# A change to a kernel

A Trainium2 kernel in raw Bass. Each change is traced through the code before it is run; then its result is given, and at the end why.

## The inputs

From the reference program:

~~~python
kernel_name = 'mk_xattn_ffn_d2_seqx_r4_0efcf5'
~~~

The reference program's inputs, by name, type and shape:

~~~text
x: float32 [4, 1024, 256]
ctx_512: float32 [4, 77, 128]
L0_xattn_Wq: float32 [256, 256]
L0_xattn_bq: float32 [256]
L0_xattn_Wk: float32 [128, 256]
L0_xattn_bk: float32 [256]
L0_xattn_Wv: float32 [128, 256]
L0_xattn_bv: float32 [256]
L0_xattn_Wo: float32 [256, 256]
L0_xattn_bo: float32 [256]
L0_ffn_wg: float32 [256, 8]
L0_ffn_w1: float32 [8, 256, 512]
L0_ffn_w3: float32 [8, 256, 512]
L0_ffn_w2: float32 [8, 512, 256]
L1_xattn_Wq: float32 [256, 256]
L1_xattn_Wkv: float32 [512, 128]
L1_xattn_Wo: float32 [256, 256]
L1_ffn_router_W: float32 [256, 15]
L1_ffn_router_b: float32 [15]
L1_ffn_sW1: float32 [256, 256]
L1_ffn_sb1: float32 [256]
L1_ffn_sW2: float32 [256, 256]
L1_ffn_sb2: float32 [256]
L1_ffn_eW1: float32 [15, 256, 256]
L1_ffn_eb1: float32 [15, 256]
L1_ffn_eW2: float32 [15, 256, 256]
L1_ffn_eb2: float32 [15, 256]
~~~

## The kernel

This version passes the check below. Parts that the changes do not touch are left out, as marked.

~~~python
from contextlib import ExitStack
from dataclasses import dataclass
from typing import Callable
import concourse.bass as bass
from concourse import mybir
ALU = mybir.AluOpType
ACT = mybir.ActivationFunctionType
F32 = mybir.dt.float32
F32R = mybir.dt.float32r
I32 = mybir.dt.int32
AX_X = mybir.AxisListType.X
P = 128
BATCH, SEQ, D = 4, 1024, 256
TOK = BATCH * SEQ
NT = TOK // P
GT = 4
GN = GT * P
NG = TOK // GN
GB = SEQ // GN
DC = D // P
KV, CTX = 77, 128
H, DH = 16, 16
HC = H // DC
# ... lines 24 to 33 left out
class Signal:
    def __init__(self, sem, events, by=1, after=None):
        self.sem, self.by, self.n = sem, by, 0
        self.events = list(events)
        start = after.last if after else 0
# ... lines 39 to 60 left out
def build(nc, A, out):
    ctx = ExitStack()
    def signal(name, events, by=1, after=None):
        sem = after.sem if after else ctx.enter_context(nc.semaphore("s_" + name))
        return Signal(sem, events, by, after)
    def landing(name, events, after=None):
        return signal(name, events, 16, after)
    def sb(stack, name, shape, dt=F32):
        return stack.enter_context(nc.sbuf_tensor(name, shape, dt))
# ... lines 70 to 75 left out
    with ctx:
        bank = [ctx.enter_context(nc.psum_tensor(f"bank{i}", [P, BANK], F32)) for i in range(8)]
# ... lines 78 to 80 left out
        head, pair = sb(ctx, "head", [P, HC]), sb(ctx, "pair", [P, 2])
# ... lines 82 to 91 left out
        PHASES = ("attn0", "gate", "swiglu", "attn1", "router")
        phase_end = ctx.enter_context(nc.semaphore("s_phase_end"))
        ln_stats = signal("ln_stats", grid(3, NG, 2 * GT))
        ln_var = signal("ln_var", grid(3, NG))
        ln_rstd = signal("ln_rstd", grid(3, NG))
        ln_out = []
        for q in range(4):
            ln_out.append(signal(f"ln_out{q}", grid(range(1 - q % 2, NG), GT), after=ln_out[q - 2] if q > 1 else None))
        ln_first = signal("ln_first", grid((0, 2), GT))
# ... lines 101 to 114 left out
        def ln_root(pool, q, g, t):
            rstd, b = t[2], g % 2
            pool.wait_ge(*ln_var(q, g))
            pool.tensor_tensor(rstd[:, b, 1, :], rstd[:, b, 0, :], neg_half[:, :], ALU.pow).then_inc(
                *ln_rstd.inc(q, g))
        def ln_apply(dve, q, g, t, xn, js, first=False):
            mv, rstd, b = t[1], t[2], g % 2
            dve.wait_ge(*ln_rstd(q, g))
            for j in js:
                dve.tensor_scalar(xn[:, j, :], x_sb[:, g * GT + j, :], mv[:, b, j, 0:1], rstd[:, b, 1, j:j + 1],
                                  ALU.subtract, ALU.mult).then_inc(
                    *(ln_first.inc(q, j) if first else ln_out[q].inc(g, j)))
        def end_of(eng, name):
            eng.drain().then_inc(phase_end, 1)
# ... lines 129 to 135 stand in the diff
        NPAIR, NCK = H // 2, H // 2 + DC
        REST = 2 * KV - P
        WIDTH = [32 * (j or 3) + REST for j in range(4)]
        START = [sum(WIDTH[j + 1:]) for j in range(4)]
        VAT = (0, 4, 5, 6)
        RING, VW = 17, DH + 1
        MASKS = ("ones", "pair1", "head_from", "head_to", "mask1", "mask_a", "mask_b", "rest1", "rest_from", "rest_to")
# ... lines 143 to 154 left out
        a_kaug_hi, a_kaug_lo = signal("a_kaug_hi", grid(2, DC, 4)), signal("a_kaug_lo", grid(2, DC, 4, 2))
        a_kaug_hi2, a_kaug_one = landing("a_kaug_hi2", grid(2)), signal("a_kaug_one", grid(2, BATCH))
        a_kleft = signal("a_kleft", grid(2, 4))
        a_v_p, a_v, a_vp = signal("a_v_p", grid(2, BATCH)), signal("a_v", grid(2, BATCH, 2)), signal(
# ... lines 159 to 165 left out
        a_max_p, a_nmax = signal("a_max_p", grid(2, NG, 4 * GT)), signal("a_nmax", grid(2, NG, 4 * GT))
        a_nmaxT_p, a_nmaxT = signal("a_nmaxT_p", grid(2, NG)), signal("a_nmaxT", grid(2, NG))
        a_s_p, a_prob = signal("a_s_p", grid(2, NG * NCK)), signal("a_prob", grid(2, NG * NCK))
        a_pv_p, a_recip, a_on = (signal("a_" + k, grid(2, NG, GT)) for k in ("pv_p", "recip", "on"))
        a_oT_p, a_oT_hi, a_oT_lo = (signal("a_oT_" + k, grid(2, NG, DC)) for k in ("p", "hi", "lo"))
        a_y_p, a_y, a_x = (signal("a_" + k, grid(2, NG, 2)) for k in ("y_p", "y", "x"))
        a_yb = signal("a_yb", grid(NG, 2))
# ... lines 173 to 178 stand in the diff
            with st:
                n = f"a{L}_"
                ln = ln_tiles(st, n)
                kaug = sb(st, n + "kaug", [P, NPAIR, BATCH, 2, KV], F32R)
                kleft = sb(st, n + "kleft", [P, DC, BATCH, sum(WIDTH)], F32R)
                kblk = [sb(st, n + f"kblk{i}", [P, DC, HC, KV], F32R) for i in range(2)]
                k_hi = sb(st, n + "k_hi", [P, DC, BATCH * KV], F32R)
# ... lines 186 to 196 left out
                q_hi, q_lo = sb(st, n + "q_hi", [P, DC, GN], F32R), sb(st, n + "q_lo", [P, DC, GN], F32R)
# ... lines 198 to 205 left out
            stage_q = late[:, 2 * D:4 * D].rearrange("p (c n) -> p c n", c=DC)
            stage_o = late[:, 4 * D:6 * D].rearrange("p (c n) -> p c n", c=DC)
            ctx_sb = late[0:KV, 6 * D:6 * D + BATCH * CTX].rearrange("p (b c) -> p b c", b=BATCH)
            ctxT = late[:, 8 * D:8 * D + BATCH * 2 * KV].rearrange("p (b i s) -> p b i s", b=BATCH, i=2)
            ctxl = late[:, 11 * D:11 * D + BATCH * P].rearrange("p (b s) -> p b s", b=BATCH)
            k_lo = oT_lo[:].rearrange("p c n -> p (c n)")[:, 0:DC * BATCH * KV].rearrange("p (c n) -> p c n", c=DC)
# ... lines 212 to 231 stand in the diff
                        m = matmul3(e, bank[1 - m_][:, :], wq_hi[:, c, ws], wq_lo[:, c, ws], xT_hi[:, c, :],
                                    xT_lo[:, c, :], c == 0, c == DC - 1)
                    m.then_inc(*a_q_p.inc(L, g, m_))
                def top(g, i):
                    m_, j, half = i // (2 * GT), i // 2 % GT, i % 2
                    b = g // GB
                    if i == 0:
                        e.wait_ge(*(a_kblk(L, b, DC - 1) if b else a_kblk0(L, DC - 1)))
# ... lines 240 to 258 stand in the diff
                    m.then_inc(*a_nmaxT_p.inc(L, g))
                def score(g, s):
                    k, b = g * NCK + s, g // GB
                    half = s // 5
                    u = (g * DC + half) % 3
                    w = bank[4 + k % 2]
# ... lines 265 to 278 left out
                        if k == 4:
                            e.wait_ge(*a_kleft(L, 3))
                        for j in (3, 2, 1, 0):
                            m = e.matmul(w[0:WIDTH[j], :], kleft[rows_, half, b, START[j]:START[j] + WIDTH[j]],
                                         qaug[u][rows_, j, :], start=(j == 3), stop=(j == 0))
                    m.then_inc(*a_s_p.inc(L, k))
# ... lines 285 to 292 stand in the diff
                def values(g, i):
                    j, half, r = i // NCK, i % NCK // 5, i % 5
                    w, b, ts = bank[6 + j % 2], g // GB, slice(j * P, (j + 1) * P)
                    if i % NCK == 0:
                        if j >= 2:
                            e.wait_ge(*a_on(L, g, j - 2))
                        elif g > 0:
# ... lines 300 to 319 left out
                def out_turn(g, c):
                    e.wait_ge(*a_on(L, g, GT - 1))
                    if g + 2 < NG:
                        e.wait_ge(*a_nmax(L, g + 2, 4 * GT - 2 + c))
                    elif g > 0:
# ... lines 325 to 330 left out
                def back(g, k):
# ... lines 332 to 339 left out
                    elif k == 12:
# ... lines 341 to 349 left out
                for b in range(BATCH):
                    m = e.transpose(bank[2][:, b * KV:(b + 1) * KV], ctx_sb[:, b, :], ident[0:KV, 0:KV])
                m.then_inc(*a_ctxT_p.inc(L))
                e.wait_ge(*a_in["wk"](L))
                e.wait_ge(*a_ctxT(L, 1))
                for m_ in range(DC):
                    e.matmul(bank[4 + m_][:, 0:BATCH * KV].rearrange("p (b s) -> p b s", b=BATCH),
                             wk[:, m_ * P:(m_ + 1) * P], ctxT[:, :, 0, :], start=True, stop=True).then_inc(
                        *a_k_p.inc(L, m_))
                for c in range(DC):
# ... lines 360 to 375 stand in the diff
                            route.pe_logits(e, g - 3, i // 2 - 2)
                        if g + 1 < NG:
                            top(g + 1, i)
# ... lines 379 to 385 stand in the diff
                            for k in range(at, at + 4):
                                back(g - 2, k)
                        if routed(g - 3):
                            if i == 2:
                                e.wait_ge(*(a_q_lo(L, g + 1, 1) if g + 1 < NG else a_nmaxT(L, NG - 1)))
                                route.pe_turn(e, g - 3, 0)
                            elif i == 4:
# ... lines 393 to 405 stand in the diff
                            out_turn(g - 1, c)
# ... lines 407 to 417 stand in the diff
                end_of(e, phase)
            def act(e):
                def apply(g, js):
                    e.wait_ge(*a_shift(g))
                    e.wait_ge(*a_xT_p(L, g - 1, DC - 1))
                    for j in js:
                        e.activation(xn[:, j, :], x_sb[:, g * GT + j, :], ACT.Identity, bias=shift[:, g % 2, j:j + 1],
                                     scale=ln[2][:, g % 2, 1, j:j + 1]).then_inc(*ln_out[q_ln].inc(g, j))
                def turned(g, c):
                    e.wait_ge(*a_xT_p(L, g, c))
                    if g > 0:
                        e.wait_ge(*a_q_p(L, g - 1, DC - 1))
                    e.activation(xT_hi[:, c, :], bank[c][:, :], ACT.Copy).then_inc(*a_xT_hi.inc(L, g, c))
                def query(g, m_):
                    e.wait_ge(*a_q_p(L, g, m_))
                    if g == 0 and biased:
                        e.wait_ge(*a_bias["bq"]())
                    if g > 0:
                        e.wait_ge(*a_qaug[((g - 1) * DC + m_) % 3](L, g - 1, m_, 11))
                        e.wait_ge(*a_max_p(L, g - 1, 4 * GT - 1))
                    e.activation(q_hi[:, m_, :], bank[1 - m_][:, :], ACT.Identity, bias=qb[:, m_:m_ + 1]).then_inc(
                        *a_q_hi.inc(L, g, m_))
# ... lines 440 to 462 left out
                ctxT_p = bank[2][:, 0:BATCH * KV].rearrange("p (b i s) -> p b i s", b=BATCH, i=1)
                e.wait_ge(*a_ctxT_p(L))
                e.activation(ctxT[:, :, :, :], ctxT_p.broadcast_to([P, BATCH, 2, KV]), ACT.Copy).then_inc(
                    *a_ctxT.inc(L, 0))
                e.wait_ge(*a_blank(L, "ctxl"))
                e.activation(ctxl.rearrange("p b (j s) -> p b j s", j=4)[:, :, :, 0:REST],
                             ctxT_p[:, :, :, KV - REST:].broadcast_to([P, BATCH, 4, REST]), ACT.Copy).then_inc(
# ... lines 470 to 476 left out
                for m_ in range(DC):
                    e.wait_ge(*a_k_p(L, m_))
                    e.activation(k_hi[:, m_, :], bank[4 + m_][:, 0:BATCH * KV], ACT.Identity,
# ... lines 480 to 482 left out
                def one_hot(b):
                    e.activation(kaug[96:96 + H, :, b, :, :],
                                 ident[96:96 + H, 96:96 + H].rearrange("p (r i o) -> p r i o", i=2, o=1).broadcast_to(
                                     [H, NPAIR, 2, KV]), ACT.Copy).then_inc(*a_kaug_one.inc(L, b))
# ... lines 487 to 494 left out
                for c in range(DC):
                    turned(0, c)
# ... lines 497 to 500 left out
                key_low(0, 1)
                for m_ in range(DC):
                    query(0, m_)
                for m_ in range(DC):
                    for r in range(4):
                        if (m_, r) not in ((0, 0), (0, 1)):
# ... lines 507 to 517 stand in the diff
                                apply(g + 2, (0, 1))
                            if g > 1:
# ... lines 520 to 526 stand in the diff
                                apply(g + 2, (2, 3))
                            if routed(g - 3):
                                route.act_turned(e, g - 3, 1)
                        if s == 1 and g > 1:
                            back(g - 2, 1)
                        if s == 2 and routed(g - 3):
                            route.act_exponent(e, g - 3)
                        if s in (2, 3) and g + 2 < NG:
                            turned(g + 2, s - 2)
                        if s == 5 and routed(g - 3):
                            route.act_behind(e, g - 3)
                        if s in (6, 8) and g + 2 < NG:
                            query(g + 2, s // 8)
# ... lines 540 to 546 left out
                end_of(e, phase)
            def dve(e):
                def turned(g, c):
                    e.wait_ge(*a_xT_hi(L, g, c))
                    e.tensor_tensor(xT_lo[:, c, :], bank[c][:, :], f(xT_hi[:, c, :]), ALU.subtract).then_inc(
                        *a_xT_lo.inc(L, g, c))
                def query(g, m_):
                    e.wait_ge(*a_q_hi(L, g, m_))
                    e.scalar_tensor_tensor(out=q_lo[:, m_, :], in0=bank[1 - m_][:, :], scalar=qb[:, m_:m_ + 1],
                                           in1=f(q_hi[:, m_, :]), op0=ALU.add, op1=ALU.subtract).then_inc(
                        *a_q_lo.inc(L, g, m_))
                def top(g, i):
                    m_, j, half = i // (2 * GT), i // 2 % GT, i % 2
                    h0 = m_ * HC + half * HC // 2
                    e.wait_ge(*a_max_p(L, g, i))
# ... lines 562 to 568 stand in the diff
                    if g > 0:
                        for m_ in range(DC):
                            e.wait_ge(*a_qmax[((g - 1) * DC + m_) % 3](L, g - 1, m_))
                    e.tensor_copy(nmaxT[:, :], bank[0][0:H, :]).then_inc(*a_nmaxT.inc(L, g))
                def make_values(b):
                    e.wait_ge(*a_v_p(L, b))
                    if b == 0 and biased:
# ... lines 576 to 578 left out
                    for i in range(2):
                        if biased:
                            e.tensor_tensor(vt[:, 2 * (b % 2) + i, :], bank[6 + i][:, 0:D], bvb[:], ALU.add).then_inc(
                                *a_v.inc(L, b, i))
                        else:
                            e.tensor_copy(vt[:, 2 * (b % 2) + i, :], bank[6 + i][:, 0:D]).then_inc(*a_v.inc(L, b, i))
# ... lines 585 to 602 left out
                def norm(g, part):
                    if part == 0:
                        e.wait_ge(*x_io[g]("load" if L == 0 else "reload"))
                        if g >= 3:
                            e.wait_ge(*ln_out[q_ln](g - 2, GT - 1))
                    ln_sums(e, q_ln, g, ln, range(2 * part, 2 * part + 2))
                    if part == 1:
                        ln_variance(e, q_ln, g, ln)
                        if L == 1 and g >= 3:
                            e.tensor_scalar(neg[:, g % 2, :], ln[1][:, g % 2, :, 0], -1.0, None, ALU.mult).then_inc(
                                *a_neg.inc(g))
                if not biased:
                    e.memset(qb[:], 0.0).then_inc(*a_nobias.inc("qb"))
                if L == 0:
                    e.wait_ge(*a_mask("rest_to"))
                    e.tensor_reduce(pair[:], head[:].rearrange("p (a i) -> p i a", i=2), AX_X, ALU.add).then_inc(
                        *a_pair.inc())
                for part in range(2):
                    norm(0, part)
                e.wait_ge(*a_wq_hi(L))
                e.tensor_tensor(wq_lo[:], stage_q, f(wq_hi[:]), ALU.subtract).then_inc(*a_wq_lo.inc(L))
                ln_apply(e, q_ln, 0, ln, xn, range(GT), first=True)
# ... lines 625 to 628 left out
                for m_ in range(DC):
                    e.wait_ge(*a_k_hi(L, m_))
                    e.scalar_tensor_tensor(out=k_lo[:, m_, :], in0=bank[4 + m_][:, 0:BATCH * KV],
                                           scalar=qb[:, DC + m_:DC + m_ + 1], in1=f(k_hi[:, m_, :]), op0=ALU.add,
                                           op1=ALU.subtract).then_inc(*a_k_lo.inc(L, m_))
                for c in range(DC):
                    turned(0, c)
                for m_ in range(DC):
                    e.tensor_tensor(
                        kblk[0][:, m_, :, :],
                        f(k_hi[:, m_, 0:KV]).rearrange("p (o s) -> p o s", o=1).broadcast_to([P, HC, KV]),
                        head[:].rearrange("p (h o) -> p h o", o=1).broadcast_to([P, HC, KV]),
                        ALU.mult).then_inc(*a_kblk0.inc(L, m_))
                for part in range(2):
                    norm(1, part)
                if biased:
# ... lines 645 to 660 stand in the diff
                        if g > 0 and i % 4 == 0 and i > 0:
                            normalise(g - 1, i // 4 - 1)
                        elif g == 0 and i % 4 == 3:
                            make_values(i // 4)
                        if g + 3 < NG and i in (1, 2):
                            norm(g + 3, i - 1)
                        if routed(g - 3):
                            if i == 6:
                                route.dve_logit(e, g - 3)
                            elif i == 9:
                                route.dve_sum(e, g - 3)
                                route.dve_top(e, g - 3, (0,))
                            elif i in (10, 11):
                                route.dve_top(e, g - 3, (i - 9,))
                            elif i == 13:
                                route.dve_top(e, g - 3, (3,))
                                route.dve_number(e, g - 3)
                            elif i == 14:
                                route.dve_count(e, g - 3)
                        if g + 2 < NG and i in (10, 11):
                            turned(g + 2, i - 10)
# ... lines 682 to 686 left out
                    if g + 1 < NG:
                        top_turned(g + 1)
                    if g + 2 < NG:
                        query(g + 2, 0)
# ... lines 691 to 697 left out
                    if g + 2 < NG:
                        query(g + 2, 1)
                end_of(e, phase)
            def pool(e):
                def normed(g):
                    ln_root(e, q_ln, g, ln)
                    if g > 0:
                        e.wait_ge(*a_xT_p(L, g - 1, DC - 1))
                    ln_apply(e, q_ln, g, ln, xn, range(GT))
                def scaled(g):
                    ln_root(e, q_ln, g, ln)
                    e.wait_ge(*ln_rstd(q_ln, g))
# ... lines 710 to 712 left out
                def key_block(b):
# ... lines 714 to 717 left out
                    for m_ in range(DC):
                        e.tensor_tensor(
                            kblk[b % 2][:, m_, :, :],
                            f(k_hi[:, m_, b * KV:(b + 1) * KV]).rearrange("p (o s) -> p o s", o=1).broadcast_to(
                                [P, HC, KV]),
                            head[:].rearrange("p (h o) -> p h o", o=1).broadcast_to([P, HC, KV]),
                            ALU.mult).then_inc(*a_kblk.inc(L, b, m_))
                def make_values(b):
                    dup = vt[:, 2 * (b % 2), :].rearrange("p (c r i d) -> p c r i d", r=4, i=2, d=DH)
                    left = vt[:, 2 * (b % 2) + 1, :].rearrange("p (c r i d) -> p c r i d", r=4, i=2, d=DH)
                    e.wait_ge(*a_v(L, b, 1))
# ... lines 729 to 743 left out
                if L == 0:
# ... lines 745 to 747 left out
                    e.affine_select(out=head[:], in_=head[:], compare_op=ALU.is_ge, fill=0.0, base=0,
                                    pattern=[[-DH, HC]], channel_multiplier=1).then_inc(*a_mask.inc("head_from"))
                    e.wait_ge(*a_mask("head_from"))
                    e.affine_select(out=head[:], in_=head[:], compare_op=ALU.is_ge, fill=0.0, base=DH - 1,
                                    pattern=[[DH, HC]], channel_multiplier=-1).then_inc(*a_mask.inc("head_to"))
                    e.memset(mask[:], 1.0).then_inc(*a_mask.inc("mask1"))
                    e.wait_ge(*a_mask("mask1"))
                    e.affine_select(out=mask[:, 0:1], in_=mask[:, 0:1], compare_op=ALU.is_ge, fill=0.0, base=KV - 1,
                                    pattern=[[0, 1]], channel_multiplier=-1).then_inc(*a_mask.inc("mask_a"))
                    e.affine_select(out=mask[:, 1:2], in_=mask[:, 1:2], compare_op=ALU.is_ge, fill=0.0, base=-KV,
# ... lines 758 to 760 left out
                    e.affine_select(out=rest[:], in_=rest[:], compare_op=ALU.is_ge, fill=0.0, base=0,
                                    pattern=[[-32, 4]], channel_multiplier=1).then_inc(*a_mask.inc("rest_from"))
                    e.wait_ge(*a_mask("rest_from"))
                    e.affine_select(out=rest[:], in_=rest[:], compare_op=ALU.is_ge, fill=0.0, base=REST - 1,
                                    pattern=[[32, 4]], channel_multiplier=-1).then_inc(*a_mask.inc("rest_to"))
                    e.wait_ge(*a_mask("rest_to"))
# ... lines 767 to 772 stand in the diff
                    ln_root(e, q_ln, 0, ln)
                if L == 0:
                    e.wait_ge(*a_pair())
                for m_ in range(DC):
                    e.wait_ge(*a_k_hi(L, m_))
# ... lines 778 to 784 stand in the diff
                                [32, 2, BATCH, KV]),
                            pair[q, :].rearrange("p (i o u) -> p i o u", o=1, u=1).broadcast_to([32, 2, BATCH, KV]),
                            ALU.mult).then_inc(*a_kaug_hi.inc(L, m_, r))
                e.wait_ge(*a_kaug_hi(L, DC - 1, 3))
                normed(1)
                e.wait_ge(*a_blank(L, "vl"))
# ... lines 791 to 801 left out
                for j in range(4):
                    e.tensor_copy(kleft[0:96 + H, :, :, START[j] + 32 * j:START[j] + 32 * j + REST],
                                  f(kaug[0:96 + H, :, :, 1, KV - REST:].rearrange("p (c r) b s -> p c r b s", r=4)[
# ... lines 805 to 826 left out
                def send(g, r, at):
                    for i in at:
                        if r + 1 < NG:
                            e.wait_ge(*a_nmax(L, r + 1, 5 * i // 4))
                        elif i > 1:
# ... lines 832 to 856 left out
                if L == 0:
                    end_of(e, phase)
                else:
                    after(e, phase)
            def sp(e):
                def load_x(g):
                    ts = slice(g * GT, (g + 1) * GT)
                    if L == 0:
                        e.dma_start(x_sb[:, ts, :], x_in[:, ts, :]).then_inc(*x_io[g].inc("load"))
                    else:
                        e.dma_start(x_sb[:, ts, :], rows(acc_d)[:, ts, :]).then_inc(*x_io[g].inc("reload"))
                def augment(g, m_):
# ... lines 869 to 873 left out
                    for r in range(4):
                        for i, (at, src) in enumerate(((0, q_hi), (32, q_hi), (64, q_lo))):
                            e.dma_start(f(qaug[u][at:at + 32, r, :]), f(src[32 * r:32 * r + 32, m_, :])).then_inc(
                                *a_qaug[u].inc(L, g, m_, 3 * r + i))
                def augment_max(g):
                    e.wait_ge(*a_nmaxT(L, g))
                    for m_ in range(DC):
                        u = (g * DC + m_) % 3
# ... lines 882 to 893 stand in the diff
                    e.dma_start(qb[:, DC:2 * DC], A["L0_xattn_bk"]).then_inc(*a_bias["bk"].inc())
                load_x(1)
                load_x(2)
                e.dma_start(wv, wv_d).then_inc(*a_in["wv"].inc(L))
                e.dma_start(stage_o, wo_d.rearrange("(c p) n -> p c n", p=P)).then_inc(*a_in["wo"].inc(L))
                if biased:
# ... lines 900 to 903 left out
                for g in range(3, NG):
                    load_x(g)
# ... lines 906 to 910 left out
                e.wait_ge(*a_kaug_hi(L, DC - 1, 3))
# ... lines 912 to 922 left out
                end_of(e, phase)
# ... lines 924 to 937 left out
        g_sel_p = signal("g_sel_p", [("turn",)] + grid(("count",), BITS)
                         + [("tot",), ("tot2",), ("score",), ("slot",)])
        def expert_choice(phase, score, slot, stage, wts):
# ... lines 941 to 963 left out
            def pe(e):
                def turn(g):
                    e.wait_ge(*ln_out[1](g, GT - 1))
                    for c in range(DC):
                        i = 2 * g + c
                        if i >= 3:
                            e.wait_ge(*g_xT((i - 3) // 2, (i - 3) % 2))
                        for j in range(GT):
                            m = e.transpose(bank[i % 3][:, j * P:(j + 1) * P],
                                            xn[:, g * GT + j, c * P:(c + 1) * P], ident[:, :])
                        m.then_inc(*g_xT_p.inc(g, c))
# ... lines 975 to 984 left out
                for g in range(NG):
                    turn(g)
# ... lines 987 to 993 left out
                m.then_inc(*g_sel_p.inc("turn"))
# ... lines 995 to 1009 left out
                end_of(e, phase)
            def act(e):
# ... lines 1012 to 1024 left out
                end_of(e, phase)
            def dve(e):
                def norm(g, part):
                    if part == 0:
                        ln_sums(e, 1, g, ln, range(GT))
                        ln_variance(e, 1, g, ln)
                    else:
                        ln_apply(e, 1, g, ln, xn[:, g * GT:(g + 1) * GT, :], range(GT))
                norm(0, 0)
                for g in range(NG):
                    if g + 1 < NG:
                        norm(g + 1, 0)
                    norm(g, 1)
                lgv = logits[:, 0:NT * E0].rearrange("p (t e) -> p t e", e=E0)
                e.wait_ge(*g_logit_p(NG - 1, GT - 1))
                e.tensor_reduce(red[:, 0, :], lgv, AX_X, ALU.max).then_inc(*g_soft.inc("max"))
# ... lines 1041 to 1043 left out
                e.tensor_reduce(red[:, 1, :], lg[:], AX_X, ALU.add).then_inc(*g_soft.inc("sum"))
# ... lines 1045 to 1051 left out
                e.wait_ge(*g_sel_p("turn"))
# ... lines 1053 to 1107 left out
                end_of(e, phase)
            def pool(e):
# ... lines 1110 to 1125 left out
                end_of(e, phase)
            def sp(e):
# ... lines 1128 to 1133 left out
                for g in range(NG):
                    ts = slice(g * GT, (g + 1) * GT)
                    e.wait_ge(*ln_out[1](g, GT - 1))
                    e.dma_start(rows(xn_d)[:, ts, :], xn[:, ts, :]).then_inc(*g_xn.inc(g))
                end_of(e, phase)
# ... lines 1139 to 1150 left out
        s_gather = [landing(f"s_gather{i}", grid(range(i, NB0, 3), GT)) for i in range(3)]
        s_stage = [landing(f"s_stage{k}", grid(E0)) for k in range(3)]
        s_w_hi, s_w_lo = signal("s_w_hi", grid(E0, 3)), signal("s_w_lo", grid(E0, 3))
        s_xs = signal("s_xs", grid(NB0, GT))
        s_xT_p, s_xT_hi, s_xT_lo = (signal("s_xT_" + k, grid(NB0, DC)) for k in ("p", "hi", "lo"))
        s_h_p = signal("s_h_p", grid(NB0, HCH, 2))
        s_silu, s_h32, s_h_hi, s_h_lo = (signal("s_" + k, grid(NB0, HCH)) for k in ("silu", "h32", "h_hi", "h_lo"))
        s_y_p, s_y = signal("s_y_p", grid(NB0, GT)), signal("s_y", grid(NB0, GT))
# ... lines 1159 to 1168 left out
        def experts_swiglu(phase, st, score, slot, stage, wts):
# ... lines 1170 to 1199 left out
            def piece(i, s):
                return [i // NBE * HCH + s] if i < NB0 and i % NBE == 0 else []
            def pe(e):
# ... lines 1203 to 1215 left out
                def turn(i, c):
                    if i > 0:
                        e.wait_ge(*s_xT_lo(i - 1, c))
                    e.wait_ge(*s_xs(i, GT - 1))
                    for j in range(GT):
                        m = e.transpose(bank[c][:, j * P:(j + 1) * P], xs[:, j, c * P:(c + 1) * P], ident[:, :])
                    m.then_inc(*s_xT_p.inc(i, c))
# ... lines 1223 to 1236 left out
                def output(i, j):
# ... lines 1238 to 1242 left out
                    elif i > 0:
# ... lines 1244 to 1253 left out
                for c in range(DC):
                    turn(0, c)
                for i in range(NB0 + 1):
                    for s in range(HCH):
                        if s in (1, 2) and i + 1 < NB0:
                            turn(i + 1, s - 1)
                        if i < NB0:
# ... lines 1261 to 1263 left out
                        for x, at in listing(i, s):
                            if 2 <= at < 6:
                                list_part(x, (at - 2) * LT)
                            elif at == 7:
                                list_turn(x)
                end_of(e, phase)
            def act(e):
# ... lines 1271 to 1285 left out
                def turned(i, c):
                    e.wait_ge(*s_xT_p(i, c))
                    if i >= 2:
                        e.wait_ge(*s_h_p(i - 2, HCH - 1, 1))
                    e.activation(xT[i % 2][0][:, c, :], bank[c][:, :], ACT.Copy).then_inc(*s_xT_hi.inc(i, c))
                def hidden(i, m_):
# ... lines 1292 to 1296 left out
                    if m_ == 0 and i + 1 < NB0:
# ... lines 1298 to 1302 left out
                def output(i, j):
                    e.wait_ge(*s_y_p(i, j))
                    if i >= 2:
                        e.wait_ge(*y0_added[i % 2](i - 2, GT - 1))
# ... lines 1307 to 1313 left out
                for c in range(DC):
                    turned(0, c)
                for i in range(NB0 + 1):
                    for s in range(HCH):
                        if s in (1, 2) and i + 1 < NB0:
                            turned(i + 1, s - 1)
                        if i < NB0:
# ... lines 1321 to 1327 left out
                end_of(e, phase)
            def dve(e):
# ... lines 1330 to 1363 left out
                def list_step(x, at):
                    if at == 0:
                        list_payload(x)
                    elif at < 5:
                        list_rows(x, (at - 1) * LT)
                    elif at == 6:
                        list_copy(x)
                    elif at == 7:
# ... lines 1372 to 1376 left out
                def turned(i, c):
                    e.wait_ge(*s_xT_hi(i, c))
                    e.tensor_tensor(xT[i % 2][1][:, c, :], bank[c][:, :], f(xT[i % 2][0][:, c, :]),
                                    ALU.subtract).then_inc(*s_xT_lo.inc(i, c))
# ... lines 1381 to 1405 left out
                for c in range(DC):
                    turned(0, c)
                for i in range(NB0 + 1):
                    for s in range(HCH):
                        if s in (1, 2) and i + 1 < NB0:
                            turned(i + 1, s - 1)
                        if i < NB0:
# ... lines 1413 to 1419 left out
                end_of(e, phase)
            def pool(e):
# ... lines 1422 to 1434 left out
                def scatter(i):
# ... lines 1436 to 1439 left out
                    if half == 0 and x > 0:
                        for k in (i - 2, i - 1):
                            e.wait_ge(*y0_added[k % 2](k, GT - 1))
                    for j in range(GT):
                        at = half * GT + j
                        e.wait_ge(*s_y(i, j))
                        e.indirect_dma_start(
                            out=acc_d, out_offset=bass.IndirectOffsetOnAxis(ap=ids[:, x, at:at + 1], axis=0),
                            in_=y_sb[i % 2][:, j, :], in_offset=None, compute_op=ALU.add).then_inc(
                            *y0_added[i % 2].inc(i, j))
# ... lines 1450 to 1452 left out
                       allow_small_or_imprecise_dtypes=True).then_inc(*s_iota.inc("tok"))
                gather(0)
                gather(1)
                for i in range(NB0 + 1):
                    if i + 2 < NB0:
                        gather(i + 2)
                    if i > 1:
                        scatter(i - 2)
                scatter(NB0 - 1)
                end_of(e, phase)
            def sp(e):
                def fetch(k):
                    x, half = divmod(k, 2)
                    src = A[f"L1_ffn_eW{half + 1}"][x] if x < E1 else A[f"L1_ffn_sW{half + 1}"]
                    e.dma_start(raw[k % 2][:], src.rearrange("(c p) n -> p c n", p=P)).then_inc(*p_raw[k % 2].inc(k))
                def store(k):
                    e.wait_ge(*p_lo(k))
                    for i, half in enumerate((half_hi, half_lo)):
                        e.dma_start(f(split_d[i][:, k * 2 * D:(k + 1) * 2 * D]),
# ... lines 1472 to 1485 left out
                end_of(e, phase)
# ... lines 1487 to 1516 left out
        class Route:
            def __init__(self, st, rstd, shift):
                n = "rt_"
                self.rstd, self.shift = rstd, shift
                self.logits = bank[2][:, HC // 2 * KV:HC // 2 * KV + GT * E1]
# ... lines 1522 to 1537 left out
            def pe_turn(self, e, g, half):
                w = bank[0]
                e.wait_ge(*ln_out[3](g, GT - 1))
                if half:
                    e.wait_ge(*r_x32(g, 0))
                elif g > 0:
# ... lines 1544 to 1549 left out
            def pe_logits(self, e, g, half):
# ... lines 1551 to 1553 left out
                elif half == 0:
# ... lines 1555 to 1572 left out
            def act_apply(self, e, g):
# ... lines 1574 to 1576 left out
                for j in range(GT):
                    t = g * GT + j
                    e.activation(self.rec[ROW_AT[g]][:, j, 0:D], x_sb[:, t, :], ACT.Identity, bias=self.shift[:, t:t + 1],
                                 scale=self.rstd[:, t:t + 1]).then_inc(*ln_out[3].inc(g, j))
# ... lines 1581 to 1611 left out
            def dve_logit(self, e, g):
# ... lines 1613 to 1620 left out
                e.tensor_reduce(red[:, 0, :], pr[:], AX_X, ALU.max).then_inc(*r_top.inc(g, "max"))
                e.wait_ge(*r_top(g, "max"))
                e.tensor_tensor(pr[:], pr[:], self.over_e(red[:, 0, :]), ALU.subtract).then_inc(*r_top.inc(g, "diff"))
            def dve_sum(self, e, g):
                e.wait_ge(*r_exp(g))
                e.tensor_reduce(self.red[:, 1, :], self.pr[:], AX_X, ALU.add).then_inc(*r_top.inc(g, "sum"))
# ... lines 1627 to 1650 left out
            def dve_count(self, e, g):
                count = self.count
                e.wait_ge(*r_top(g, "chosen"))
                e.tensor_reduce(self.sel[:], self.chosen[:].rearrange("p t k e -> p t e k"), AX_X, ALU.add).then_inc(
# ... lines 1655 to 1666 left out
            def dve_place(self, e, g):
# ... lines 1668 to 1675 left out
                e.tensor_reduce(self.slot_f[:], self.chosen[:], AX_X, ALU.add).then_inc(*r_top.inc(g, "slot_f"))
# ... lines 1677 to 1717 left out
        def router(phase, keep, room, braw, blo, row_expert, row_n, blank, per, per_i, end_i):
# ... lines 1719 to 1722 left out
            def pe(e):
# ... lines 1724 to 1732 left out
                end_of(e, phase)
# ... lines 1734 to 1736 left out
            def act(e):
# ... lines 1738 to 1748 left out
                end_of(e, phase)
            def dve(e):
# ... lines 1751 to 1797 left out
                e.tensor_reduce(expert_f[:], past, AX_X, ALU.add).then_inc(*r_block.inc("expert"))
# ... lines 1799 to 1802 left out
                e.tensor_reduce(blkf[:, 0, :], past, AX_X, ALU.add).then_inc(*r_block.inc("row"))
# ... lines 1804 to 1815 left out
                end_of(e, phase)
            def pool(e):
# ... lines 1818 to 1830 left out
                after(e, phase)
            def sp(e):
# ... lines 1833 to 1853 left out
                end_of(e, phase)
            return Phase(pe, act, dve, pool, sp)
        b_load = [landing(f"b_load{i}", grid(range(i, NU, XG), CB), a) for i, a in enumerate(a_qmax + [g_xn])]
        b_xT_p, b_xT_hi, b_xT_lo = (signal("b_xT_" + k, grid(NU), after=a) for k, a in (
            ("p", s_xT_p), ("hi", s_xT_hi), ("lo", s_xT_lo)))
        b_h_p, b_h32 = signal("b_h_p", grid(NU), after=s_h_p), signal("b_h32", grid(NU), after=s_h32)
        b_hT_p, b_hT_hi, b_hT_lo = (signal("b_hT_" + k, grid(NU), after=a) for k, a in (
            ("p", s_silu), ("hi", s_h_hi), ("lo", s_h_lo)))
        b_id = signal("b_id", grid(NU, CB + 2), after=s_xs)
        b_y_p, b_y = signal("b_y_p", grid(NU), after=s_y_p), signal("b_y", grid(NU), after=s_y)
        b_stored = [landing(f"b_stored{i}", grid(range(i, NU, YB), CB), s_gather[i]) for i in range(YB)]
        f_xn = signal("f_xn", grid(NG), after=ln_out[3])
        f_xT_p = signal("f_xT_p", grid(NG, DC), after=r_xT_p)
        f_x_hi, f_x_lo = signal("f_x_hi", grid(NG, DC), after=r_x32), signal("f_x_lo", grid(NG, DC))
        f_h_p, f_h_hi, f_h_lo = (signal("f_" + k, grid(NG, N2)) for k in ("h_p", "h_hi", "h_lo"))
        f_y_p, f_sum = signal("f_y_p", grid(NG, 2)), signal("f_sum", grid(NG, 2 + TOP))
        class Shared:
# ... lines 1871 to 1873 left out
            def turn(self, e, g):
                e.wait_ge(*f_xn(g))
                for c in range(DC):
                    e.wait_ge(*(f_x_lo(g - 1, c) if g else b_xT_lo(NU - 1)))
                    for j in range(GT):
                        m = e.transpose(bank[c][:, j * P:(j + 1) * P], self.xn[:, j, c * P:(c + 1) * P], ident[:, :])
                    m.then_inc(*f_xT_p.inc(g, c))
# ... lines 1881 to 1899 left out
            def turned(self, e, g):
                for c in range(DC):
                    e.wait_ge(*f_xT_p(g, c))
                    e.activation(self.x[g % 2][0][c], bank[c][:, :], ACT.Copy).then_inc(*f_x_hi.inc(g, c))
# ... lines 1904 to 1930 left out
        def experts_relu(keep, xg, xT, h32, hT, y_sb, own, place, ids, xn):
# ... lines 1932 to 1936 left out
            def pe(e):
                expert = {}
                def turn(w, src):
                    for c in range(2):
                        for j in range(CB):
                            m = e.transpose(w[:, (c * CB + j) * P:(c * CB + j + 1) * P], src[:, j, c * P:(c + 1) * P],
                                            ident[:, :])
                    return m
# ... lines 1945 to 1958 left out
                def turn_x(i):
# ... lines 1960 to 1962 left out
                    turn(bank[i % 2], xg[i % XG]).then_inc(*b_xT_p.inc(i))
# ... lines 1964 to 1968 left out
                def turn_h(i):
# ... lines 1970 to 1972 left out
                    turn(bank[4 + i % 2], h32[i % 2]).then_inc(*b_hT_p.inc(i))
# ... lines 1974 to 1981 left out
                for s in range(-3, NU):
# ... lines 1983 to 1988 left out
                    if s == NU - 2:
                        first.turn(e, 0)
# ... lines 1991 to 1993 left out
            def act(e):
                for s in range(-3, NU):
# ... lines 1996 to 2016 left out
                    if s == NU - 2:
                        first.turned(e, 0)
# ... lines 2019 to 2029 left out
                    elif s == NU - 2:
                        first.apply(e, 1)
                first.act_hidden(e, 0)
            def dve(e):
# ... lines 2034 to 2036 left out
                def destination(i):
# ... lines 2038 to 2050 left out
                    e.tensor_reduce(to[:], own[:], AX_X, ALU.add).then_inc(*b_id.inc(i, CB))
# ... lines 2052 to 2090 left out
        def shared(keep, xn, x0, h0, results):
# ... lines 2092 to 2098 left out
            def pe(e):
# ... lines 2100 to 2113 left out
                steps.turn(e, 1)
                for g in range(NG):
                    if g + 1 < NG:
                        steps.hidden(e, g + 1)
                    if g + 2 < NG:
                        steps.turn(e, g + 2)
                    output(g)
            def act(e):
                steps.turned(e, 1)
                steps.apply(e, 2)
                for g in range(1, NG):
                    steps.act_hidden(e, g)
                    if g + 1 < NG:
                        steps.turned(e, g + 1)
# ... lines 2128 to 2165 left out
        with ExitStack() as st:
# ... lines 2167 to 2171 left out
            swiglu = experts_swiglu("swiglu", st, score, slot, stage, wts)
# ... lines 2173 to 2190 left out
        def _(eng):
            attn0.sp(eng)
            gate.sp(eng)
            swiglu.sp(eng)
# ... lines 2195 to 2199 left out
        def _(eng):
            attn0.pool(eng)
            gate.pool(eng)
            swiglu.pool(eng)
# ... lines 2204 to 2208 left out
        def _(eng):
            attn0.act(eng)
            gate.act(eng)
            swiglu.act(eng)
# ... lines 2213 to 2217 left out
        def _(eng):
            attn0.dve(eng)
            gate.dve(eng)
            swiglu.dve(eng)
# ... lines 2222 to 2226 left out
        def _(eng):
            attn0.pe(eng)
            gate.pe(eng)
            swiglu.pe(eng)
# ... lines 2231 to 2258 left out
~~~

## The check

Each version is built for the chip and then run in the instruction-level simulator with its race detector on. The run must end, and the outputs must be finite and agree with the reference within bounds. A version can fail by a data race, a semaphore race, a deadlock, NaN or inf, wrong values, a read of memory that it has not written, or a refusal by the build. The simulator fills memory that was never written with NaN and refuses most reads of bytes that still belong to an earlier tile.

## Change 1, to the kernel above

~~~diff
--- before.py
+++ after.py
@@ -129,7 +129,10 @@
             after(eng, name)
         def after(eng, name):
             at = PHASES.index(name)
-            eng.wait_ge(phase_end, 5 * (at + 1) - max(0, at - 2))
+            eng.wait_ge(phase_end, 5 * (at + 1) - max(0, at - 1))
+            if name == "swiglu":
+                eng.wait_ge(*y0_added[0](NB0 - 2, GT - 1))
+                eng.wait_ge(*y0_added[1](NB0 - 1, GT - 1))
         NBE = CAP // GN
         NB0 = E0 * NBE
         y0_added = [landing(f"y0_added{i}", grid(range(i, NB0, 2), GT)) for i in range(2)]
@@ -173,6 +176,8 @@
         a_neg, a_shift = (signal("a_" + k, grid(range(3, NG))) for k in ("neg", "shift"))
         def attention(L, phase, wq_d, wk_d, wv_d, wo_d, biased):
             q_ln = 2 * L
+            def top_bank(g, i):
+                return bank[(2, 3, 6, 7)[i % 4]] if g == 0 else bank[2 + i % 2]
             def routed(g):
                 return L == 1 and g >= 0
             st = ExitStack()
@@ -212,20 +217,20 @@
             vt = on
             def pe(e):
                 def turn(g, c):
-                    if g == 1 and c == 0:
-                        e.wait_ge(*a_nmaxT(L, 0))
                     if g > 0:
                         e.wait_ge(*a_q_lo(L, g - 1, 1 - c))
+                        e.wait_ge(*ln_out[q_ln](g, GT - 1))
                     if g >= 4 and c == 1:
                         e.wait_ge(*a_y(L, g - 4, 1))
-                    e.wait_ge(*(ln_out[q_ln](g, GT - 1) if g else ln_first(q_ln, GT - 1)))
                     for j in range(GT):
+                        if g == 0 and c == 0:
+                            e.wait_ge(*ln_first(q_ln, j))
                         m = e.transpose(bank[c][:, j * P:(j + 1) * P], xn[:, j, c * P:(c + 1) * P], ident[:, :])
                     m.then_inc(*a_xT_p.inc(L, g, c))
                 def query(g, m_):
                     e.wait_ge(*a_xT_lo(L, g, DC - 1))
                     e.wait_ge(*a_wq_lo(L))
-                    if m_ == 1 and g > 1:
+                    if m_ == 1 and g > 0:
                         e.wait_ge(*a_nmaxT(L, g - 1))
                     ws = slice(m_ * P, (m_ + 1) * P)
                     for c in range(DC):
@@ -240,19 +245,22 @@
                     e.wait_ge(*a_q_lo(L, g, m_))
                     if i == 8 and routed(g - 4):
                         e.wait_ge(*r_top(g - 4, "logit"))
+                    elif g == 0:
+                        if i >= 4:
+                            e.wait_ge(*a_nmax(L, 0, i - 4))
                     elif i >= 2:
                         e.wait_ge(*a_nmax(L, g, i - 2))
                     elif g >= 3:
                         e.wait_ge(*a_oT_lo(L, g - 3, i))
-                    elif g > 0:
+                    else:
                         e.wait_ge(*a_nmax(L, g - 1, 4 * GT - 2 + i))
                     hs = slice(half * HC // 2, (half + 1) * HC // 2)
-                    e.matmul(bank[2 + i % 2][:, 0:HC // 2 * KV], q_hi[:, m_, j * P:(j + 1) * P],
+                    e.matmul(top_bank(g, i)[:, 0:HC // 2 * KV], q_hi[:, m_, j * P:(j + 1) * P],
                              kblk[b % 2][:, m_, hs, :].rearrange("p h s -> p (h s)"), start=True,
                              stop=True).then_inc(*a_max_p.inc(L, g, i))
                 def top_turn(g):
                     e.wait_ge(*a_nmax(L, g, 4 * GT - 1))
-                    if 0 < g < NG - 1:
+                    if g < NG - 1:
                         e.wait_ge(*a_xT_lo(L, g + 1, 0))
                     for j in range(GT):
                         m = e.transpose(bank[0][0:H, j * P:(j + 1) * P], nmax[:, j, :], ident[:, :])
@@ -285,8 +293,7 @@
                 def make_values(b):
                     e.wait_ge(*a_in["wv"](L))
                     e.wait_ge(*a_ctxT(L, 1))
-                    if b > 0:
-                        e.wait_ge(*a_v(L, b - 1, 1))
+                    e.wait_ge(*(a_v(L, b - 1, 1) if b else a_nmax(L, 0, 4 * GT - 1)))
                     e.matmul(bank[6][:, 0:D], ctxT[:, b, :, :].rearrange("p i s -> p (i s)")[:, 0:P], wv, start=True,
                              stop=True)
                     e.matmul(bank[7][:, 0:D], ctxl[:, b, :], wv, start=True, stop=True).then_inc(*a_v_p.inc(L, b))
@@ -360,16 +367,9 @@
                     turn(0, c)
                 for m_ in range(DC):
                     query(0, m_)
-                for i in range(4 * GT):
-                    top(0, i)
-                top_turn(0)
-                for c in range(DC):
-                    turn(1, c)
-                for m_ in range(DC):
-                    query(1, m_)
-                for g in range(NG + 1):
+                for g in range(-1, NG + 1):
                     for i in range(4 * GT):
-                        if i in range(3, 14, 2) and g < NG:
+                        if i in range(3, 14, 2) and 0 <= g < NG:
                             score(g, i // 2 - 1)
                         if routed(g - 3) and i in (4, 6):
                             e.wait_ge(*(a_nmax(L, g + 1, i - 2) if g + 1 < NG else a_oT_lo(L, g - 2, 0)))
@@ -379,7 +379,7 @@
                         if g > 0:
                             for k in range(i * NCK * GT // (4 * GT), (i + 1) * NCK * GT // (4 * GT)):
                                 values(g - 1, k)
-                        elif i % 4 == 3:
+                        elif g == 0 and i % 4 == 3:
                             make_values(i // 4)
                         if g > 1 and i in (0, 1, 2, 4, 5, 6):
                             at = (0, 4, 8, 8, 12, 16, 20)[i]
@@ -393,13 +393,13 @@
                                 route.pe_turn(e, g - 3, 1)
                         if g + 2 < NG and i in (8, 9):
                             turn(g + 2, i - 8)
-                    if g < NG:
+                    if 0 <= g < NG:
                         score(g, 6)
                     if g + 2 < NG:
                         query(g + 2, 0)
                     if g + 1 < NG:
                         top_turn(g + 1)
-                    if g < NG:
+                    if 0 <= g < NG:
                         score(g, 7)
                     if g > 0:
                         for c in range(DC):
@@ -407,11 +407,11 @@
                     if routed(g - 3):
                         e.wait_ge(*a_on(L, g - 1, 2))
                         route.pe_ranks(e, g - 3)
-                    if g < NG:
+                    if 0 <= g < NG:
                         score(g, 8)
                     if g + 2 < NG:
                         query(g + 2, 1)
-                    if g < NG:
+                    if 0 <= g < NG:
                         score(g, 9)
                 for k in range(24):
                     back(NG - 1, k)
@@ -507,11 +507,7 @@
                             key_low(m_, r)
                 one_hot(2)
                 one_hot(3)
-                for c in range(DC):
-                    turned(1, c)
-                for m_ in range(DC):
-                    query(1, m_)
-                for g in range(NG + 1):
+                for g in range(-1, NG + 1):
                     for s in range(NCK):
                         if s == 0:
                             if L == 1 and 3 <= g + 2 < NG:
@@ -520,7 +516,7 @@
                                 back(g - 2, 0)
                             if routed(g - 3):
                                 route.act_turned(e, g - 3, 0)
-                        if g < NG:
+                        if 0 <= g < NG:
                             exp(g, s)
                         if s == 0:
                             if L == 1 and 3 <= g + 2 < NG:
@@ -562,7 +558,7 @@
                     if i == 0 and g > 0:
                         e.wait_ge(*a_nmaxT_p(L, g - 1))
                     e.tensor_reduce(nmax[:, j, h0:h0 + HC // 2],
-                                    bank[2 + i % 2][:, 0:HC // 2 * KV].rearrange("p (h s) -> p h s", s=KV), AX_X,
+                                    top_bank(g, i)[:, 0:HC // 2 * KV].rearrange("p (h s) -> p h s", s=KV), AX_X,
                                     ALU.max, negate=True).then_inc(*a_nmax.inc(L, g, i))
                 def top_turned(g):
                     e.wait_ge(*a_nmaxT_p(L, g))
@@ -645,16 +641,7 @@
                     e.wait_ge(*a_bias["bq"]())
                 for m_ in range(DC):
                     query(0, m_)
-                for i in range(4 * GT):
-                    top(0, i)
-                    if i in (8, 9):
-                        norm(2, i - 8)
-                top_turned(0)
-                for c in range(DC):
-                    turned(1, c)
-                for m_ in range(DC):
-                    query(1, m_)
-                for g in range(NG + 1):
+                for g in range(-1, NG + 1):
                     for i in range(4 * GT):
                         if g + 1 < NG:
                             top(g + 1, i)
@@ -767,6 +754,7 @@
                 e.memset(f(kleft[:]), 0.0).then_inc(*a_blank.inc(L, "kleft"))
                 if L == 1:
                     ln_root(e, q_ln, 0, ln)
+                    e.wait_ge(*ln_first(q_ln, GT - 1))
                 e.memset(vp[:], 0.0).then_inc(*a_blank.inc(L, "vp"))
                 e.memset(vl[:], 0.0).then_inc(*a_blank.inc(L, "vl"))
                 if L == 0:
@@ -778,7 +766,7 @@
                     for r in range(4):
                         q = slice(32 * r, 32 * r + 32)
                         i = 4 * m_ + r
-                        e.wait_ge(*(a_kaug_hi(L, (i - 1) // 4, (i - 1) % 4) if i else ln_rstd(q_ln, 0)))
+                        e.wait_ge(*(a_kaug_hi(L, (i - 1) // 4, (i - 1) % 4) if i else ln_first(q_ln, GT - 1)))
                         e.tensor_tensor(
                             kaug[0:32, m_ * 4 + r, :, :, :].rearrange("p b i s -> p i b s"),
                             f(k_hi[q, m_, :]).rearrange("p (o b s) -> p o b s", o=1, b=BATCH).broadcast_to(
@@ -882,12 +870,9 @@
                         e.dma_start(f(qaug[u][96:96 + H, :, :]),
                                     f(nmaxT[:, :]).rearrange("p (o t) -> p o t", o=1).broadcast_to([H, 4, GN])
                                     ).then_inc(*a_qmax[u].inc(L, g, m_))
-                if L == 1:
-                    e.wait_ge(*y0_added[0](NB0 - 2, GT - 1))
-                    e.wait_ge(*y0_added[1](NB0 - 1, GT - 1))
+                load_x(0)
                 e.dma_start(ctx_sb[:, :, :], A["ctx_512"].rearrange("b s c -> s b c")).then_inc(*a_in["ctx"].inc(L))
                 e.dma_start(wk, wk_d).then_inc(*a_in["wk"].inc(L))
-                load_x(0)
                 e.dma_start(stage_q, wq_d.rearrange("(c p) n -> p c n", p=P)).then_inc(*a_in["wq"].inc(L))
                 if biased:
                     e.dma_start(qb[:, 0:DC], A["L0_xattn_bq"]).then_inc(*a_bias["bq"].inc())
~~~

### Trace

1. Diff inventory, in order.
 - `after`: subtracts `max(0, at - 1)` instead of `at - 2`, and adds two `y0_added` waits on every engine after "swiglu". Semaphores `phase_end`, `y0_added`.
 - `top_bank`: group 0 uses banks 2, 3, 6, 7; other groups use 2, 3.
 - PE `turn`, `query`: moved waits on `a_nmaxT`, `ln_out`, `ln_first`; banks 0, 1.
 - PE `top`, `top_turn`: distance 4 for g == 0; `a_xT_lo(L, g + 1, 0)` now also for g = 0.
 - PE `make_values`: the first call waits on `a_nmax(L, 0, 15)`; banks 6, 7.
 - PE, ACT, DVE loops: the unrolled group 0/1 prologue becomes trip g = -1, with `0 <= g` guards on PE and ACT.
 - DVE `top`: reads `top_bank`.
 - Pool: waits on `ln_first(q_ln, 3)` for L == 1 after `ln_root`, and before the first `kaug_hi`.
 - SP: `load_x(0)` goes first; the L == 1 `y0_added` waits leave.

2. Counts of `phase_end`. `end_of` does `eng.drain().then_inc(phase_end, 1)`, and the engine then waits; `after` alone only waits. Printed tails:
 - attn0: PE, ACT, DVE, SP and Pool (`if L == 0: end_of`) give 5, total 5.
 - gate: five `end_of`, total 10.
 - swiglu: PE, ACT, DVE and SP end in `end_of`; Pool ends in `scatter(NB0 - 1)` then `end_of(e, phase)`. Five, total 15.
 - attn1: Pool takes `after(e, phase)`, so 4, total 19.
 - router: Pool `after(e, phase)`, so 4, total 23.

 The old formula gives 5, 10, 15, 19, 23, an exact match.

3. The new formula gives at=0: 5; at=1: 10; at=2: 15-1 = 14; at=3: 20-2 = 18; at=4: 25-3 = 22. Did the swiglu Pool lose its increment? No hunk touches that function, and its printed tail is still `end_of`. So five increments take the semaphore from 10 to 15 and the wait asks for 14. Any four of the five engines can meet it. The same surplus persists: attn1 reaches 19 against 18, router 23 against 22.

4. Could something else fix which four arrive? The engines run their own instruction streams and are ordered only by semaphores. The added waits `y0_added[0](NB0 - 2, GT - 1)` and `y0_added[1](NB0 - 1, GT - 1)` stand after the `phase_end` wait. They prove that the last scatters landed, hence that `s_y` was complete. They do not order the drains of PE, ACT, DVE, SP and Pool against each other. Pool waits for `s_y(i, j)` before its last scatters, but no printed line places, say, the SP drain before the Pool drain. The set of increments meeting 14 is therefore not determined.

5. Is it harmless for memory? A wait of 14 no longer proves that the fifth engine has finished swiglu. PE may be released while ACT or SP has not drained. The `y0_added` waits cover much of the data chain, but not every SP access. At attn1's end, 18 of 19 lets router start with one engine still in attention, with no extra wait at all. Buffers are reused between phases there. The semaphore condition at swiglu's end comes first.

6. PE trip g = -1. `top(0, i)` for i = 0..3 goes to banks 2, 3, 6, 7; i = 4 waits on `a_nmax(L, 0, 0)` for bank 2, and i = 15 on `a_nmax(L, 0, 11)` for bank 7. Bank 2 held `ctxT_p`; PE waited on `a_ctxT(L, 1)` before the key matmuls. `top(1, 0)` takes the `else` and waits on `a_nmax(L, 0, 14)`, beyond bank 2's last use at i = 12; `top(1, 1)` waits on 15, beyond bank 3's i = 13. Values reuse banks 6 and 7 only after `a_nmax(L, 0, 15)`. Closed.

7. Banks 0 and 1 around the removed `a_nmaxT(L, 0)` wait. `turn(1, 0)` at i = 8 needs `a_q_lo(L, 0, 1)`, the last read of bank 0; `turn(1, 1)` needs `a_q_lo(L, 0, 0)` for bank 1. `query(1, 0)` writes bank 1 after `a_xT_lo(L, 1, 1)`. `top_turn(0)` writes bank 0 after `a_xT_lo(L, 1, 0)`. `query(1, 1)` writes bank 0 after `a_nmaxT(L, 0)`, which `if m_ == 1 and g > 0` now supplies. Each handover has its wait.

8. Does trip -1 deadlock? DVE order: `top(0, ·)` with `norm(2, ·)` at i = 1, 2 and `turned(1, ·)` at 10, 11; then `top_turned(0)`, `query(1, 0)`, `query(1, 1)`. PE order: `query(1, 0)`, `top_turn(0)`, `query(1, 1)`. ACT does `turned(1, ·)` at s = 2, 3 and `query(1, ·)` at s = 6, 8, needing `a_qaug` of group 0 and `a_max_p(L, 0, 15)`. PE issues all of group 0's maxima before `query(1, 0)`, and qaug depends on `q_lo` of group 0. No cycle appears in the printed lines. DVE lines 682 to 686 and 691 to 697 are left out.

9. `ln_first`. PE waits for each j before the c = 0 transposes, so c = 1 is covered by the same queue's earlier waits. `ln_root(0)` precedes Pool's new wait for L == 1, and DVE's `ln_apply(..., first=True)` needs that root. The place of the `ctxl` blank is left out, so its relation to ACT is not judged.

10. `load_x(0)` for L == 1 reads `acc_d`. SP passes `after(e, "swiglu")` first, which now holds both final `y0_added` waits. The scatter data has landed, since the Trainium skill's page "DMA: Bandwidth & Descriptors" says that only the full completion count proves landing. This move holds.

11. Weighing. The bank rotation and the folded prologue close on printed waits. The barrier count does not: 15 increments against a wait of 14, on every schedule, with unordered engines supplying them. Extra increments cannot make the wait hang. The first failure forecast is a semaphore race at the wait after swiglu, with data races across the loosened phase ends as a possible later symptom.

Verdict before the run: it fails with a semaphore race (chance of passing: 5 in 100).

### Result

The version failed with a semaphore race.

~~~text
SemaphoreRace: Pool (I-3432) increments semaphore 109:s_phase_end from 14 to 15 and is not ordered after SP (I-523)'s wait for it >= 14, which can be met by DVE (I-9251) (incremented it to 12), PE (I-15670) (incremented it to 13), Activation (I-5881) (incremented it to 14) and also by PE (I-15670) (incremented it to 13), Activation (I-5881) (incremented it to 14) and this update: on hardware the wait may pass after either.
~~~

## Trying a fix

Step 3 found it: `at - 1` asks for 14, while Pool's kept `end_of` (I-3432) supplies a fifteenth increment beside those of SP, DVE, PE and Activation. Pool must stop incrementing there; the new `y0_added` waits on every engine stand for its end, so `after` completes the change.

~~~diff
--- before.py
+++ after.py
@@ -1445,5 +1445,5 @@
                         scatter(i - 2)
                 scatter(NB0 - 1)
-                end_of(e, phase)
+                after(e, phase)
             def sp(e):
                 def fetch(k):
~~~

The increments now total 5, 10, 14, 18 and 22, exactly the waits, so no subset can meet one early. Without Pool's drain, only the landed last scatters prove its end. They follow its earlier waits and gathers in queue order, but Pool work in the left-out lines of swiglu might lack a consumer and race with attn1. Its printed work is signalled, so a pass is likely. Chance of passing: 88 in 100.

The patched version passed the check.

The run confirms, in the simulator and not on a chip, that four counted increments against 14 clear the race. The patch cures the count; it gives up Pool's drain, so the landed last scatters stand for Pool's end. "Pool must stop incrementing there" is too strong: `at - 2` would also match the counts. The forecast guessed at left-out Pool lines. The other hunks were not tested alone, so none is proven.

## Why change 1 failed

The deciding rule: an increment that a wait for at least a count did not count is a race when it could stand in for one that the wait counted and is ordered neither after the wait nor after the increments that the wait counted. The message names Pool's fifteenth increment as such a one for SP's wait for 14. Before the change, each `phase_end` wait asked for every increment supplied so far, so no engine's increment could stand in for another's.

On a chip, Pool arriving last looks mostly harmless, because `y0_added` covers its scatters. But Pool's surplus increment could stand in for an unfinished engine, here and at the 18 and 22 waits; whether data is then damaged is not run, and the printed lines do not settle it.

The trace in hindsight. The forecast was right. Step 3 decided it, and the message confirms the surplus. Step 4 rightly saw that the `y0_added` waits follow the `phase_end` wait and do not order the drains. Step 8 rested partly on left-out DVE lines, and step 9 left the `ctxl` blank open; the patched version, which keeps those hunks, passed, which settles both for the simulator only. The loosened ends of attn1 and router named in steps 3 and 5 are absent from the patched version, where the counts are 18 and 22.

To carry over. When a change alters a shared barrier's threshold formula, recount the increments of every engine phase by phase, and check that an engine dropped from the count really stopped incrementing and that its outstanding work has its own wait.
